# A change to a kernel

A Trainium2 kernel in raw Bass. Each change is traced through the code before it is run; then its result is given, and at the end why.

## The inputs

From the reference program:

~~~python
kernel_name = 'mk_adj_resnorm_d4_adj_r2_9a5f46'
~~~

The reference program's inputs, by name, type and shape:

~~~text
x: float32 [32, 256, 256]
adj: float32 [32, 256, 256]
L0_gnn_W: float32 [256, 256]
L0_gnn_b: float32 [256]
L1_gnn_kernel: float32 [256, 256]
L2_gnn_kernel: float32 [256, 256]
L2_gnn_bias: float32 [256]
L3_gnn_Wv: float32 [256, 256]
L3_gnn_bv: float32 [256]
L3_gnn_aw: float32 [512, 1]
L3_gnn_ab: float32 [1]
L3_gnn_Wk: float32 [3, 256, 256]
L3_gnn_bk: float32 [3, 256]
~~~

## The kernel

This version passes the check below. Parts that the changes do not touch are left out, as marked.

~~~python
from contextlib import ExitStack
import concourse.bass as bass
from concourse import mybir
P = 128
SLOTS = 4
EPS = 1e-5
FP = mybir.dt.float32
FR = mybir.dt.float32r
ALU = mybir.AluOpType
ACT = mybir.ActivationFunctionType
def build(nc, x, xT, adjT, w0, w1, w2, wk, wvT, aw, bv, ab, b0, b2, bk, out):
    B = x.shape[0]
    N = x.shape[2] // 2
    F = N
    GROUPS = B // SLOTS
    C = 2 * N
    FA = F + 2
    with ExitStack() as ctx:
        def sb(name, shape, dt=FP):
            return ctx.enter_context(nc.sbuf_tensor(name, shape, dt))
        def sem(name):
            return ctx.enter_context(nc.semaphore(name))
        def sem4(name):
            return [sem(f"{name}{g}") for g in range(SLOTS)]
        def slots(name, cols, dt=FP):
            return [sb(f"{name}{g}", [P, cols], dt) for g in range(SLOTS)]
        W0 = sb("W0", [P, 2, F])
        W1 = [sb(f"W1_{s}", [P, 2, F], FR) for s in ("hi", "lo")]
        W2 = [sb(f"W2_{s}", [P, 2, F], FR) for s in ("hi", "lo")]
        WA = [sb(f"WA_{s}", [P, 2, FA], FR) for s in ("hi", "lo")]
        WB = [sb(f"WB_{s}", [P, 2, 2 * F], FR) for s in ("hi", "lo")]
# ... lines 32 to 37 left out
        e_const = sb("e_const", [P, 1])
        ab_bc = sb("ab_bc", [P, 1])
        aw_sb = sb("aw_sb", [P, 2, 2])
        bv_sb = sb("bv_sb", [P, 2])
        xT_in = slots("xT_in", C)
# ... lines 43 to 46 left out
        X2 = slots("X2_", C)
        X3 = slots("X3_", C)
        adj_hi, adj_lo = slots("adj_hi", C, FR), slots("adj_lo", C, FR)
        h_hi, h_lo = slots("h_hi", 2 * FA, FR), slots("h_lo", 2 * FA, FR)
        P2 = slots("P2_", 2 * FA)
        nod_hi, nod_lo = slots("nod_hi", C, FR), slots("nod_lo", C, FR)
        fea_hi, fea_lo = slots("fea_hi", C, FR), slots("fea_lo", C, FR)
        tmp = slots("tmp", C)
        P0 = slots("P0_", C)
        P1 = slots("P1_", C)
        stats = slots("stats", 12)
        mv = [slots(f"mv{l}_", 4) for l in range(4)]
        nmean = [slots(f"nmean{l}_", 2) for l in range(4)]
        powin = [slots(f"powin{l}_", 4) for l in range(4)]
        rstd = [slots(f"rstd{l}_", 4) for l in range(4)]
        nmr3 = slots("nmr3_", 2)
        rinv = slots("rinv", 2)
        absum = slots("absum", 2)
        mask = slots("mask", 2)
        logit = slots("logit", 6)
        ring = [ctx.enter_context(nc.psum_tensor(f"ring{g}", [P, C], FP)) for g in range(SLOTS)]
        pair = [ctx.enter_context(nc.psum_tensor(f"pair{i}", [P, 2, 512], FP)) for i in range(2)]
        xT_loaded, adj_loaded = sem4("xT_loaded"), sem4("adj_loaded")
        x_loaded, adj3_loaded = sem4("x_loaded"), sem4("adj3_loaded")
        s1_done, s2_done, s3_done, s4_done = sem("s1_done"), sem("s2_done"), sem4("s3_done"), sem("s4_done")
# ... lines 72 to 76 left out
        h_hi_ready, h_ready = sem("h_hi_ready"), sem("h_ready")
        deg_ready, z0_ready = sem("deg_ready"), sem("z0_ready")
# ... lines 79 to 81 left out
        nm_ready = [sem(f"nm{l}_ready") for l in range(4)]
        pin_ready = [sem(f"pin{l}_ready") for l in range(4)]
        rstd_ready = [sem(f"rstd{l}_ready") for l in range(4)]
        rstdm_ready, nmr3_ready = sem("rstdm_ready"), sem("nmr3_ready")
        x_ready = [sem4(f"x{l}_ready") for l in range(4)]
        x1_hi_ready, x1_lo_ready = sem("x1_hi_ready"), sem("x1_lo_ready")
        absum_ready, mask_ready = sem4("absum_ready"), sem("mask_ready")
# ... lines 89 to 92 left out
        z2_ready = sem("z2_ready")
        x3T_hi_ready, x3T_ready = sem("x3T_hi_ready"), sem("x3T_ready")
        logit_ready, P0_ready = sem("logit_ready"), sem("P0_ready")
        P12_ready, Q_ready = sem("P12_ready"), sem("Q_ready")
# ... lines 97 to 99 left out
        x3_free = sem4("x3_free")
        c_loaded, pool_c, bk_ready = sem("c_loaded"), sem("pool_c"), sem("bk_ready")
        u_done, u_ready, e_const_ready = sem("u_done"), sem("u_ready"), sem("e_const_ready")
        w0_loaded = sem("w0_loaded")
        w_hi_ready, w_ready = sem("w_hi_ready"), sem("w_ready")
        def count(g, k):
            return SLOTS * k + g + 1
        def nodes(tile):
            return tile[:, :].rearrange("p (t f) -> p t f", t=2)
        def diag(tile):
            return tile[:, :].rearrange("p (j c) -> p j c", c=P)[:, 0:4:3, :]
        def mixed(tile):
            return tile[:, :].rearrange("p (t f) -> p t f", t=2)
        u_stage = P1[3][:, 0:4].rearrange("p (t c) -> p t c", t=2)
# ... lines 114 to 119 left out
        C_LOADED = 16 * (len(c_loads) + 4)
        block = ctx.enter_context(nc.Block())
        @block.sync
        def _(sp):
            def graph(dram, g, k):
                return dram[bass.ds(k * SLOTS + g, 1)].rearrange("a p c -> (a p) c")
            def load_xT(g, kn, before=True):
                if before:
                    sp.wait_ge(s1_done, count(g, kn - 1))
                sp.dma_start(xT_in[g][:, :], graph(xT, g, kn)).then_inc(xT_loaded[g], 16)
            def load_x(g, kn, before=True):
                if before:
                    sp.wait_ge(absum_ready[g], kn)
                sp.dma_start(X0[g][:, :], graph(x, g, kn)).then_inc(x_loaded[g], 16)
            def load_adj(g, kn, before=True):
                if before:
                    sp.wait_ge(diag_ready[g], kn)
                sp.dma_start(adj_in[g][:, :], graph(adjT, g, kn)).then_inc(adj_loaded[g], 16)
            def load_adj3(g, k, before=True):
                if before:
                    sp.wait_ge(al_ready[g], k)
                sp.dma_start(adj3_in[g][:, :], graph(adjT, g, k)).then_inc(adj3_loaded[g], 16)
            def store(g, k):
                sp.wait_ge(x_ready[3][g], k + 1)
                sp.dma_start(graph(out, g, k), X3[g][:, :]).then_inc(x3_free[g], 16)
            def iteration(k, left):
                if left >= 2:
                    for g in range(SLOTS):
                        load_xT(g, k + 2)
                if left >= 1:
                    for g in range(SLOTS):
                        load_adj3(g, k + 1)
                if left >= 2:
                    for load in (load_x, load_adj):
                        for g in range(SLOTS):
                            load(g, k + 2)
                for g in range(SLOTS):
                    store(g, k)
            for load in (load_xT, load_adj, load_x, load_adj3):
                for g in range(SLOTS):
                    load(g, 0, before=False)
            for load in (load_xT, load_x, load_adj):
                for g in range(SLOTS):
                    load(g, 1)
            with sp.Fori(0, GROUPS - 2) as k:
                iteration(k, 2)
            iteration(GROUPS - 2, 1)
            iteration(GROUPS - 1, 0)
            for g in range(SLOTS):
                sp.wait_ge(x3_free[g], 16 * GROUPS + 16)
        @block.tensor
        def _(pe):
# ... lines 172 to 179 left out
            def product_whole(dst, lhs, rhs):
                for i, o in enumerate(dst):
                    for t in range(2):
                        last = mm(o, lhs[:, t, i * P:(i + 1) * P], rhs[:, t, :], start=t == 0, stop=t == 1)
                return last
            def cols(parts, g):
                return lambda s, t, i: parts[s][g][:, t * N + i * P:t * N + (i + 1) * P]
            def rows(parts, g):
                return lambda s, t: parts[s][g][:, t * N:(t + 1) * N]
            adj, nod, fea = (adj_hi, adj_lo), (nod_hi, nod_lo), (fea_hi, fea_lo)
            def halves(g):
                return [ring[g][:, 0:N], ring[g][:, N:2 * N]]
            def s1(g, kn, before):
                pe.wait_ge(xT_loaded[g], 16 * kn + 16)
                if before:
                    pe.wait_ge(z2_ready, count(g, kn - 1))
                product_whole(halves(g), nodes(xT_in[g]), W0).then_inc(s1_done, 1)
            def s2(g, kn):
                pe.wait_ge(h_ready, count(g, kn))
                pe.wait_ge(adj_ready, count(g, kn))
                if g >= 2:
                    pe.wait_ge(z0_ready, count(g - 2, kn))
                product([pair[g % 2][:, i, 0:FA] for i in range(2)], cols(adj, g),
                        lambda s, t: mixed((h_hi, h_lo)[s][g])[:, t, :]).then_inc(s2_done, 1)
            def s3(g, kn, before):
                pe.wait_ge(x1_lo_ready, count(g, kn))
                if before:
                    pe.wait_ge(e_ready, count(g, kn - 1))
                product(halves(g), cols(nod, g), rows(adj, g)).then_inc(s3_done[g], 1)
            def s4(g, kn):
                pe.wait_ge(t1_ready, count(g, kn))
                product(halves(g), cols(fea, g), lambda s, t: W1[s][:, t, :]).then_inc(s4_done, 1)
            def s5(g, kn, before):
                pe.wait_ge(xd_lo_ready, count(g, kn))
                pe.wait_ge(diag_ready[g], kn + 1)
                if before:
                    pe.wait_ge(z3_ready, count(g, kn - 1))
                product(halves(g), cols(nod, g), rows(adj, g)).then_inc(s5_done[g], 1)
            def s6(g, k):
                pe.wait_ge(t2_ready, count(g, k))
                product(halves(g), cols(fea, g), lambda s, t: W2[s][:, t, :]).then_inc(s6_done, 1)
            def s7(g, k):
                pe.wait_ge(x_ready[2][g], k + 1)
                for f in range(2):
                    for t in range(2):
                        last = nc.tensor.transpose(ring[g][:, f * N + t * P:f * N + (t + 1) * P],
                                                   nodes(X3[g])[:, t, f * P:(f + 1) * P], ident[:, :])
                last.then_inc(s7_done[g], 1)
            def s8a(g, k, last):
                pe.wait_ge(x3T_ready, count(g, k))
                if g >= 1:
                    pe.wait_ge(P0_ready, count(g - 1, k))
                elif not last:
                    pe.wait_ge(z0_ready, count(2, k + 1))
                product([pair[0][:, i, 0:FA] for i in range(2)], cols(fea, g),
                        lambda s, t: WA[s][:, t, :]).then_inc(s8a_done, 1)
            def s8b(g, k, last):
                if g >= 1:
                    pe.wait_ge(P12_ready, count(g - 1, k))
                elif not last:
                    pe.wait_ge(z0_ready, count(3, k + 1))
                product([pair[1][:, i, :] for i in range(2)], cols(fea, g),
                        lambda s, t: WB[s][:, t, :]).then_inc(s8b_done, 1)
            def s9(g, k):
                pe.wait_ge(logit_ready, count(g, k))
                for t in range(2):
                    last = nc.tensor.transpose(ring[g][:, t * P:(t + 1) * P],
                                               logit[g][:, 4 + t:5 + t].to_broadcast([P, P]), ident[:, :])
                last.then_inc(s9_done, 1)
            def s10(g, k):
# ... lines 250 to 253 left out
                if g >= 2:
                    pe.wait_ge(Q_ready, count(g - 2, k))
                product_whole([pair[g % 2][:, i, 0:FA] for i in range(2)], nodes(tmp[g]), mixed(P2[g])).then_inc(s10_done, 1)
            def s11(g, k, last):
                pe.wait_ge(Q_ready, count(g, k))
                if not last:
                    pe.wait_ge(y_ready[1][g], k + 2)
                product_whole(halves(g), nodes(tmp[g]), nodes(P1[g])).then_inc(s11_done, 1)
            def iteration(k, last):
                n = not last
                for g in range(SLOTS):
                    s6(g, k)
                for g in range(SLOTS if n else 0):
                    s1(g, k + 1, True)
                for i in range(SLOTS + 4):
                    if n and i < SLOTS:
                        s2(i, k + 1)
                    if 1 <= i <= SLOTS:
                        s7(i - 1, k)
                    if i >= 4:
                        s9(i - 4, k)
                    if 3 <= i < SLOTS + 3:
                        s8a(i - 3, k, last)
                        s8b(i - 3, k, last)
                for g in range(SLOTS if n else 0):
                    s3(g, k + 1, True)
                for g in range(SLOTS):
                    s10(g, k)
                for g in range(SLOTS if n else 0):
                    s4(g, k + 1)
                for g in range(SLOTS):
                    s11(g, k, last)
                for g in range(SLOTS if n else 0):
                    s5(g, k + 1, True)
            pe.wait_ge(w0_loaded, 16)
            for g in range(SLOTS):
                s1(g, 0, False)
            pe.wait_ge(c_loaded, C_LOADED)
            for f in range(2):
                for t in range(2):
                    mm(pair[1][:, 0, 2 * f:2 * f + 2], P1[0][:, t * F + f * P:t * F + (f + 1) * P], aw_sb[:, t, :],
                       start=t == 0, stop=t == 1)
            for t in range(2):
                last = mm(pair[1][:, 0, 4:6], bv_sb[:, t:t + 1].to_broadcast([P, P]), aw_sb[:, t, :], start=t == 0, stop=t == 1)
            last.then_inc(u_done, 1)
            pe.wait_ge(w_ready, 1)
            for g in range(SLOTS):
                s2(g, 0)
            for g in range(SLOTS):
                s3(g, 0, False)
            for g in range(SLOTS):
                s4(g, 0)
            for g in range(SLOTS):
                s5(g, 0, False)
            with pe.Fori(0, GROUPS - 1) as k:
                iteration(k, False)
            iteration(GROUPS - 1, True)
        @block.scalar
        def _(act):
            def copy(dst, src):
                return nc.scalar.activation(dst, src, ACT.Copy)
            def h_split(g, kn):
                act.wait_ge(s1_done, count(g, kn))
                copy(mixed(h_hi[g])[:, :, 0:F], nodes(ring[g])).then_inc(h_hi_ready, 1)
            def z0(g, kn):
                act.wait_ge(rinv0_ready, count(g, kn))
                for t in range(2):
                    last = nc.scalar.activation(nodes(X1[g])[:, t, :], pair[g % 2][:, t, 0:F], ACT.Identity,
                                                scale=rinv[g][:, t:t + 1])
                last.then_inc(z0_ready, 1)
            def x1_hi(g, kn):
                act.wait_ge(x_ready[0][g], kn + 1)
                copy(nod_hi[g][:, :], X1[g][:, :]).then_inc(x1_hi_ready, 1)
            def x1_sum(g, kn):
# ... lines 328 to 332 left out
            def adj_split(g, kn):
                act.wait_ge(adj_loaded[g], 16 * kn + 16)
                act.wait_ge(s5_done[g], kn)
                copy(adj_hi[g][:, :], adj_in[g][:, :]).then_inc(adj_hi_ready, 1)
            def from_ring(g, done, k, dst, ready):
                act.wait_ge(done[g], k + 1)
                copy(dst[g][:, :], ring[g][:, :]).then_inc(ready, 1)
            def xd_hi(g, k):
                act.wait_ge(x_ready[1][g], k + 1)
                for t in range(2):
                    last = nc.scalar.activation(nod_hi[g][:, t * F:(t + 1) * F], nodes(X2[g])[:, t, :], ACT.Identity,
                                                scale=rstd[0][g][:, 2 + t:3 + t])
                last.then_inc(xd_hi_ready, 1)
# ... lines 346 to 349 left out
            def p12(g, k):
                act.wait_ge(s8b_done, count(g, k))
                copy(nodes(P1[g]), pair[1][:, :, 0:F])
                copy(mixed(P2[g])[:, :, 0:F], pair[1][:, :, F:2 * F]).then_inc(P12_ready, 1)
            def slope(g, k):
                act.wait_ge(s9_done, count(g, k))
                act.wait_ge(logit_ready, count(g, k))
                for t in range(2):
                    last = nc.scalar.activation(tmp[g][:, t * N:(t + 1) * N], ring[g][:, 0:N], ACT.Identity,
                                                scale=0.2, bias=logit[g][:, 2 + t:3 + t])
                last.then_inc(sl_ready, 1)
            def exp(g, k):
                act.wait_ge(e_ready, count(g, k))
                nc.scalar.activation(tmp[g][:, :], tmp[g][:, :], ACT.Exp).then_inc(ex_ready, 1)
            def norm3(g, k):
                act.wait_ge(nmr3_ready, count(g, k))
                for t in range(2):
                    last = nc.scalar.activation(nodes(X3[g])[:, t, :], nodes(X3[g])[:, t, :], ACT.Identity,
                                                scale=rstd[3][g][:, t:t + 1], bias=nmr3[g][:, t:t + 1])
                last.then_inc(x_ready[3][g], 1)
            def layer1(k):
                for g in range(SLOTS):
                    from_ring(g, s3_done, k, fea_hi, t1_hi_ready)
                    x1_sum(g, k)
                    diag_hi(g, k)
            def layer2_front(k):
                for g in range(SLOTS):
                    xd_hi(g, k)
                for g in range(SLOTS):
                    from_ring(g, s5_done, k, fea_hi, t2_hi_ready)
            def iteration(k, last):
                n = not last
                if n:
                    for g in range(SLOTS):
                        adj_split(g, k + 1)
                    for g in range(SLOTS):
                        h_split(g, k + 1)
                for i in range(SLOTS + 2):
                    if n and i < SLOTS:
                        z0(i, k + 1)
                    if i >= 2:
                        from_ring(i - 2, s7_done, k, fea_hi, x3T_hi_ready)
                for i in range(SLOTS + 1):
                    if i < SLOTS:
                        p12(i, k)
                        if n:
                            x1_hi(i, k + 1)
                        slope(i, k)
                    if i >= 1:
                        exp(i - 1, k)
                if n:
                    layer1(k + 1)
                    layer2_front(k + 1)
                for g in range(SLOTS):
                    norm3(g, k)
            act.dma_start(W0[:, :, :], w0.rearrange("p (t f) -> p t f", t=2)).then_inc(w0_loaded, 16)
            for tile, dram in c_loads:
                act.dma_start(tile[:, :], dram).then_inc(c_loaded, 16)
            act.dma_start(b0_bc[:, :], b0.to_broadcast([P, F])).then_inc(c_loaded, 16)
            act.dma_start(b2_bc[:, :], b2.to_broadcast([P, F])).then_inc(c_loaded, 16)
            act.dma_start(bk_in[:, :], bk.to_broadcast([P, 3 * F])).then_inc(c_loaded, 16)
            act.dma_start(ab_bc[:, :], ab.to_broadcast([P, 1])).then_inc(c_loaded, 16)
            act.wait_ge(c_loaded, C_LOADED)
            act.wait_ge(u_ready, 1)
            for w, columns, stage in staged:
# ... lines 415 to 422 left out
                x1_hi(g, 0)
            layer1(0)
            layer2_front(0)
            with act.Fori(0, GROUPS - 1) as k:
                iteration(k, False)
            iteration(GROUPS - 1, True)
        @block.gpsimd
        def _(pool):
            ts, tt = nc.gpsimd.tensor_scalar, nc.gpsimd.tensor_tensor
            def x_bias(g, kn):
                pool.wait_ge(x_loaded[g], 16 * kn + 16)
                tt(nodes(X0[g]), nodes(X0[g]), b0_bc[:, :].unsqueeze(1).to_broadcast([P, 2, F]), ALU.add).then_inc(xb_ready, 1)
            def adj_low(g, kn):
                pool.wait_ge(adj_hi_ready, count(g, kn))
                tt(adj_lo[g][:, :], adj_in[g][:, :], adj_hi[g][:, :], ALU.subtract).then_inc(adj_ready, 1)
            def x1_lo(g, kn):
                pool.wait_ge(x1_hi_ready, count(g, kn))
                tt(nod_lo[g][:, :], X1[g][:, :], nod_hi[g][:, :], ALU.subtract).then_inc(x1_lo_ready, 1)
            def y0(g, kn):
                pool.wait_ge(xb_ready, count(g, kn))
                pool.wait_ge(z0_ready, count(g, kn))
                tt(X0[g][:, :], X0[g][:, :], X1[g][:, :], ALU.add).then_inc(y_ready[0][g], 1)
            def scales(l, g, k):
                n = 4 if l == 0 else 2
                pool.wait_ge(mv_ready[l], count(g, k))
                tt(powin[l][g][:, 0:2], mv[l][g][:, 1:4:2], eps[:, :], ALU.add).then_inc(pin_ready[l], 1)
                pool.wait_ge(pin_ready[l], count(g, k))
                if l == 0:
                    pool.wait_ge(deg_ready, count(g, k))
                tt(rstd[l][g][:, 0:n], powin[l][g][:, 0:n], minus_half[:, 0:n], ALU.pow).then_inc(rstd_ready[l], 1)
                if l == 1:
                    pool.wait_ge(rstd_ready[l], count(g, k))
                    pool.wait_ge(mask_ready, count(g, k))
                    tt(rstd[l][g][:, 0:2], rstd[l][g][:, 0:2], mask[g][:, :], ALU.mult).then_inc(rstdm_ready, 1)
                if l == 3:
                    pool.wait_ge(rstd_ready[l], count(g, k))
                    pool.wait_ge(nm_ready[l], count(g, k))
                    tt(nmr3[g][:, :], nmean[l][g][:, :], rstd[l][g][:, 0:2], ALU.mult).then_inc(nmr3_ready, 1)
            def norm0(g, k):
                pool.wait_ge(pool_c, 3)
                pool.wait_ge(rstd_ready[0], count(g, k))
                pool.wait_ge(nm_ready[0], count(g, k))
                for t in range(2):
                    last = ts(nodes(X1[g])[:, t, :], nodes(X0[g])[:, t, :], nmean[0][g][:, t:t + 1], rstd[0][g][:, t:t + 1],
                              ALU.add, ALU.mult)
                last.then_inc(x_ready[0][g], 1)
            def alpha(g, k):
                pool.wait_ge(ex_ready, count(g, k))
                pool.wait_ge(adj3_loaded[g], 16 * k + 16)
                tt(tmp[g][:, :], tmp[g][:, :], adj3_in[g][:, :], ALU.mult).then_inc(al_ready[g], 1)
            def diag_sum(g, k):
                pool.wait_ge(adj_ready, count(g, k))
                ident2 = ident[:, :].unsqueeze(1).to_broadcast([P, 2, P])
                tt(diag(adj_in[g]), diag(adj_in[g]), ident2, ALU.add).then_inc(dsum_ready, 1)
            def diag_lo(g, k):
                pool.wait_ge(dhi_ready, count(g, k))
                tt(diag(adj_lo[g]), diag(adj_in[g]), diag(adj_hi[g]), ALU.subtract).then_inc(diag_ready[g], 1)
            def layer0(k):
                for g in range(SLOTS):
                    y0(g, k)
                for g in range(SLOTS):
                    scales(0, g, k)
                    norm0(g, k)
                    x1_lo(g, k)
            def layer1(k):
                for g in range(SLOTS):
                    diag_lo(g, k)
                for g in range(SLOTS):
                    scales(1, g, k)
            def iteration(k, last):
                n = not last
                if n:
                    for g in range(SLOTS - 1):
                        adj_low(g, k + 1)
                for g in range(2):
                    scales(2, g, k)
                if n:
                    adj_low(SLOTS - 1, k + 1)
                    for g in range(2):
                        x_bias(g, k + 1)
                for g in range(2, SLOTS):
                    scales(2, g, k)
                if n:
                    for g in range(2, SLOTS):
                        x_bias(g, k + 1)
                    layer0(k + 1)
                    for g in range(SLOTS):
                        diag_sum(g, k + 1)
                for g in range(SLOTS):
                    alpha(g, k)
                if n:
                    layer1(k + 1)
                for g in range(SLOTS):
                    scales(3, g, k)
            pool.memset(ident[:, :], 0.0).then_inc(pool_c, 1)
            pool.wait_ge(pool_c, 1)
            pool.affine_select(out=ident[:, :], in_=ident[:, :], compare_op=ALU.not_equal, fill=1.0, base=0,
                               pattern=[[-1, P]], channel_multiplier=1).then_inc(pool_c, 1)
            pool.memset(minus_half[:, :], -0.5)
            pool.memset(eps[:, :], EPS).then_inc(pool_c, 1)
            pool.wait_ge(pool_c, 3)
            pool.wait_ge(c_loaded, C_LOADED)
            tt(bk_bc[:, :], bk_in[:, 0:F], bk_in[:, F:2 * F], ALU.add).then_inc(pool_c, 1)
            pool.wait_ge(pool_c, 4)
            tt(bk_bc[:, :], bk_bc[:, :], bk_in[:, 2 * F:3 * F], ALU.add).then_inc(bk_ready, 1)
            for g in range(SLOTS):
                adj_low(g, 0)
            for g in range(SLOTS):
                x_bias(g, 0)
            layer0(0)
            for g in range(SLOTS):
                diag_sum(g, 0)
            layer1(0)
            with pool.Fori(0, GROUPS - 1) as k:
                iteration(k, False)
            iteration(GROUPS - 1, True)
        @block.vector
        def _(dve):
            ts, tt, stt = nc.vector.tensor_scalar, nc.vector.tensor_tensor, nc.vector.scalar_tensor_tensor
            def from_ring(g, hi_ready, k, hi, lo, ready):
                dve.wait_ge(hi_ready, count(g, k))
                tt(lo[g][:, :], ring[g][:, :], hi[g][:, :], ALU.subtract).then_inc(ready, 1)
            def h_low(g, kn):
                dve.wait_ge(h_hi_ready, count(g, kn))
                tt(mixed(h_lo[g])[:, :, 0:F], nodes(ring[g]), mixed(h_hi[g])[:, :, 0:F], ALU.subtract).then_inc(h_ready, 1)
            def statistics(l, g, k, y):
                dve.wait_ge(y_ready[l][g], k + 1)
                for t in range(2):
                    last = nc.vector.bn_stats(stats[g][:, 6 * t:6 * t + 6], nodes(y[g])[:, t, :])
                last.then_inc(st_ready[l], 1)
            def moments(l, g, k, y):
                dve.wait_ge(e_const_ready, 2)
                dve.wait_ge(st_ready[l], count(g, k))
                for t in range(2):
# ... lines 557 to 560 left out
            def sums0(g, kn):
                dve.wait_ge(s2_done, count(g, kn))
                sums = pair[g % 2][:, :, F]
                ts(powin[0][g][:, 2:4], sums, 1.0, None, ALU.add).then_inc(deg_ready, 1)
                nc.vector.reciprocal(rinv[g][:, :], sums).then_inc(rinv0_ready, 1)
            def norm(l, g, k, src, dst, scale_ready):
                if l == 2:
                    dve.wait_ge(x3_free[g], 16 * k + 16)
                dve.wait_ge(scale_ready, count(g, k))
                dve.wait_ge(nm_ready[l], count(g, k))
                for t in range(2):
                    last = ts(nodes(dst[g])[:, t, :], nodes(src[g])[:, t, :], nmean[l][g][:, t:t + 1], rstd[l][g][:, t:t + 1],
                              ALU.add, ALU.mult)
                last.then_inc(x_ready[l][g], 1)
            def layer1_mask(g, kn):
                dve.wait_ge(absum_ready[g], kn + 1)
                ts(mask[g][:, :], absum[g][:, :], 0.0, None, ALU.is_gt).then_inc(mask_ready, 1)
            def y1(g, k):
                dve.wait_ge(s4_done, count(g, k))
                stt(X1[g][:, :], ring[g][:, :], 0.0, X1[g][:, :], ALU.max, ALU.add).then_inc(y_ready[1][g], 1)
            def xd_lo(g, k):
                dve.wait_ge(xd_hi_ready, count(g, k))
                for t in range(2):
                    last = stt(nod_lo[g][:, t * F:(t + 1) * F], nodes(X2[g])[:, t, :], rstd[0][g][:, 2 + t:3 + t],
                               nod_hi[g][:, t * F:(t + 1) * F], ALU.mult, ALU.subtract)
                last.then_inc(xd_lo_ready, 1)
# ... lines 587 to 595 left out
            def p0(g, k):
                dve.wait_ge(s8a_done, count(g, k))
                ts(logit[g][:, 0:2], pair[0][:, :, F], e_const[:, 0:1], None, ALU.add)
                ts(logit[g][:, 2:4], pair[0][:, :, F], e_const[:, 0:1], 0.2, ALU.add, ALU.mult)
                nc.vector.tensor_copy(logit[g][:, 4:6], pair[0][:, :, F + 1]).then_inc(logit_ready, 1)
                tt(nodes(P0[g]), pair[0][:, :, 0:F], bk_bc[:, :].unsqueeze(1).to_broadcast([P, 2, F]), ALU.add).then_inc(P0_ready, 1)
            def leaky(g, k):
                dve.wait_ge(sl_ready, count(g, k))
                for t in range(2):
                    last = stt(tmp[g][:, t * N:(t + 1) * N], ring[g][:, 0:N], logit[g][:, t:t + 1], tmp[g][:, t * N:(t + 1) * N],
                               ALU.add, ALU.max)
                last.then_inc(e_ready, 1)
# ... lines 608 to 623 left out
            def y3(g, k):
                dve.wait_ge(z3_ready, count(g, k))
                stt(X3[g][:, :], P0[g][:, :], 0.0, X3[g][:, :], ALU.max, ALU.add).then_inc(y_ready[3][g], 1)
            def norm_start(l, a, k, y):
                for step in (statistics, moments):
                    for g in (a, a + 1):
                        step(l, g, k, y)
            def layer0(g, k):
                statistics(0, g, k, X0)
                moments(0, g, k, X0)
            def layer1(k):
                for a in (0, 2):
                    for g in (a, a + 1):
                        y1(g, k)
                    norm_start(1, a, k, X1)
                for g in range(SLOTS):
                    norm(1, g, k, X1, X2, rstdm_ready)
            def layer2_middle(g, k):
                from_ring(g, t2_hi_ready, k, fea_hi, fea_lo, t2_ready)
            def iteration(k, last):
                n = not last
                for a in (0, 2):
                    for step in (y2, y2b):
                        for g in (a, a + 1):
                            step(g, k)
                    if a == 2:
                        for g in (0, 1):
                            norm(2, g, k, X2, X3, rstd_ready[2])
                    norm_start(2, a, k, X2)
                for a in (0, 2):
                    if n:
                        h_low(a, k + 1)
                        h_low(a + 1, k + 1)
                    if a == 0:
                        for g in (2, 3):
                            norm(2, g, k, X2, X3, rstd_ready[2])
                for i in range(SLOTS + 2):
                    if n and i < SLOTS:
                        sums0(i, k + 1)
                    if i >= 2:
                        from_ring(i - 2, x3T_hi_ready, k, fea_hi, fea_lo, x3T_ready)
                for g in range(SLOTS):
                    p0(g, k)
                    if n:
                        layer0(g, k + 1)
                    leaky(g, k)
                if n:
                    for g in range(SLOTS):
                        from_ring(g, t1_hi_ready, k + 1, fea_hi, fea_lo, t1_ready)
                    for g in range(SLOTS):
                        layer1_mask(g, k + 1)
                for g in range(SLOTS):
                    q(g, k)
                if n:
                    layer1(k + 1)
                for g in range(SLOTS):
                    z3(g, k)
                    if n:
                        xd_lo(g, k + 1)
                for a in (0, 2):
                    for g in (a, a + 1):
                        if n:
                            layer2_middle(g, k + 1)
                    for g in (a, a + 1):
                        y3(g, k)
                    norm_start(3, a, k, X3)
            for g in range(SLOTS):
                nc.vector.memset(mixed(h_hi[g])[:, :, F:FA].bitcast(FP), 1.0)
                nc.vector.memset(mixed(P2[g])[:, :, F:FA], 1.0)
                nc.vector.memset(mixed(h_lo[g])[:, :, F:FA].bitcast(FP), 0.0).then_inc(x3_free[g], 16)
            dve.wait_ge(u_done, 1)
            dve.wait_ge(c_loaded, C_LOADED)
            nc.vector.tensor_copy(u_stage, pair[1][:, 0, 0:4].rearrange("p (t c) -> p t c", t=2)).then_inc(u_ready, 1)
            ts(e_const[:, :], pair[1][:, 0, 4:5], ab_bc[:, 0:1], None, ALU.add).then_inc(e_const_ready, 1)
            dve.wait_ge(e_const_ready, 1)
            tt(e_const[:, :], pair[1][:, 0, 5:6], e_const[:, :], ALU.add).then_inc(e_const_ready, 1)
            dve.wait_ge(e_const_ready, 2)
            dve.wait_ge(bk_ready, 1)
            dve.wait_ge(w_hi_ready, 1)
            for w, columns, stage in staged:
                last = tt(w[1][:, :, columns], stage, w[0][:, :, columns], ALU.subtract)
# ... lines 705 to 716 left out
                xd_lo(g, 0)
            for g in range(SLOTS):
                layer2_middle(g, 0)
            with dve.Fori(0, GROUPS - 1) as k:
                iteration(k, False)
            iteration(GROUPS - 1, True)
def kernel(x, adj, L0_gnn_W, L0_gnn_b, L1_gnn_kernel, L2_gnn_kernel, L2_gnn_bias, L3_gnn_Wv, L3_gnn_bv, L3_gnn_aw,
           L3_gnn_ab, L3_gnn_Wk, L3_gnn_bk):
    import numpy as np
    import concourse.bacc as bacc
    from concourse.bass_utils import run_bass_kernel_spmd
    B, N, F = x.shape
    C = 2 * N
    def by_feature(w):
        w = np.asarray(w)
        return w.reshape(2, P, -1).transpose(1, 0, 2).reshape(P, -1)
    def nodes_last(a):
        return a.reshape(B, -1, P, 2).transpose(0, 1, 3, 2).reshape(B, -1, N)
    x, adj = np.asarray(x), np.asarray(adj)
    xT = nodes_last(x.transpose(0, 2, 1)).reshape(B, 2, P, N).transpose(0, 2, 1, 3).reshape(B, P, C)
    adjT = nodes_last(adj.transpose(0, 2, 1)).reshape(B, P, C)
    data = {
        "x": x.reshape(B, P, C), "xT": xT, "adjT": adjT,
        "w0": by_feature(L0_gnn_W), "w1": by_feature(L1_gnn_kernel), "w2": by_feature(L2_gnn_kernel),
        "wk": np.stack([by_feature(w) for w in np.asarray(L3_gnn_Wk)]),
        "wvT": by_feature(np.asarray(L3_gnn_Wv).T),
        "aw": by_feature(np.asarray(L3_gnn_aw).reshape(2, F).T), "bv": by_feature(np.asarray(L3_gnn_bv).reshape(F, 1)),
        "ab": np.asarray(L3_gnn_ab).reshape(1, 1), "b0": np.asarray(L0_gnn_b).reshape(1, F),
        "b2": np.asarray(L2_gnn_bias).reshape(1, F), "bk": np.asarray(L3_gnn_bk).reshape(1, 3 * F),
    }
    data = {name: np.ascontiguousarray(a) for name, a in data.items()}
    nc = bacc.Bacc("TRN2", target_bir_lowering=False, num_devices=1)
    drams = {name: nc.dram_tensor(f"{name}_dram", a.shape, mybir.dt.from_np(a.dtype), kind="ExternalInput").ap()
             for name, a in data.items()}
    out = nc.dram_tensor("out_dram", (B, P, C), FP, kind="ExternalOutput").ap()
    build(nc, out=out, **drams)
    result = run_bass_kernel_spmd(nc, [{f"{name}_dram": a for name, a in data.items()}], core_ids=[0])
    return result.results[0]["out_dram"].reshape(B, N, F)
~~~

## The check

Each version is built for the chip and then run in the instruction-level simulator with its race detector on. The run must end, and the outputs must be finite and agree with the reference within bounds. A version can fail by a data race, a semaphore race, a deadlock, NaN or inf, wrong values, a read of memory that it has not written, or a refusal by the build. The simulator fills memory that was never written with NaN and refuses most reads of bytes that still belong to an earlier tile.

## Change 1, to the kernel above

~~~diff
--- before.py
+++ after.py
@@ -59,7 +59,7 @@
         nmean = [slots(f"nmean{l}_", 2) for l in range(4)]
         powin = [slots(f"powin{l}_", 4) for l in range(4)]
         rstd = [slots(f"rstd{l}_", 4) for l in range(4)]
-        nmr3 = slots("nmr3_", 2)
+        nmr = {l: slots(f"nmr{l}_", 2) for l in (2, 3)}
         rinv = slots("rinv", 2)
         absum = slots("absum", 2)
         mask = slots("mask", 2)
@@ -82,7 +82,8 @@
         nm_ready = [sem(f"nm{l}_ready") for l in range(4)]
         pin_ready = [sem(f"pin{l}_ready") for l in range(4)]
         rstd_ready = [sem(f"rstd{l}_ready") for l in range(4)]
-        rstdm_ready, nmr3_ready = sem("rstdm_ready"), sem("nmr3_ready")
+        rstdm_ready = sem("rstdm_ready")
+        nmr_ready = {l: sem(f"nmr{l}_ready") for l in (2, 3)}
         x_ready = [sem4(f"x{l}_ready") for l in range(4)]
         x1_hi_ready, x1_lo_ready = sem("x1_hi_ready"), sem("x1_lo_ready")
         absum_ready, mask_ready = sem4("absum_ready"), sem("mask_ready")
@@ -102,6 +103,8 @@
         u_done, u_ready, e_const_ready = sem("u_done"), sem("u_ready"), sem("e_const_ready")
         w0_loaded = sem("w0_loaded")
         w_hi_ready, w_ready = sem("w_hi_ready"), sem("w_ready")
+        def h_bank(g):
+            return pair[g // 2][:, g % 2, :]
         def count(g, k):
             return SLOTS * k + g + 1
         def nodes(tile):
@@ -191,11 +194,13 @@
                 return [ring[g][:, 0:N], ring[g][:, N:2 * N]]
             def s1(g, kn, before):
                 pe.wait_ge(xT_loaded[g], 16 * kn + 16)
+                if not before and kn == 1:
+                    pe.wait_ge(z0_ready, count(2 + g // 2, 0))
                 if before:
-                    pe.wait_ge(z2_ready, count(g, kn - 1))
-                product_whole(halves(g), nodes(xT_in[g]), W0).then_inc(s1_done, 1)
+                    pe.wait_ge(Q_ready, count(2 + g // 2, kn - 2))
+                product_whole([h_bank(g)[:, 0:N], h_bank(g)[:, N:2 * N]], nodes(xT_in[g]), W0).then_inc(s1_done, 1)
             def s2(g, kn):
-                pe.wait_ge(h_ready, count(g, kn))
+                pe.wait_ge(h_ready, count(min(2 * g + 1, 3), kn))
                 pe.wait_ge(adj_ready, count(g, kn))
                 if g >= 2:
                     pe.wait_ge(z0_ready, count(g - 2, kn))
@@ -259,22 +264,19 @@
                 if not last:
                     pe.wait_ge(y_ready[1][g], k + 2)
                 product_whole(halves(g), nodes(tmp[g]), nodes(P1[g])).then_inc(s11_done, 1)
-            def iteration(k, last):
-                n = not last
+            def iteration(k, left):
+                n, last = left >= 1, left == 0
                 for g in range(SLOTS):
                     s6(g, k)
                 for g in range(SLOTS if n else 0):
-                    s1(g, k + 1, True)
-                for i in range(SLOTS + 4):
-                    if n and i < SLOTS:
-                        s2(i, k + 1)
-                    if 1 <= i <= SLOTS:
-                        s7(i - 1, k)
-                    if i >= 4:
-                        s9(i - 4, k)
-                    if 3 <= i < SLOTS + 3:
-                        s8a(i - 3, k, last)
-                        s8b(i - 3, k, last)
+                    s2(g, k + 1)
+                for i in range(SLOTS + 1):
+                    if i < SLOTS:
+                        s7(i, k)
+                    if i >= 1:
+                        s8a(i - 1, k, last)
+                        s8b(i - 1, k, last)
+                        s9(i - 1, k)
                 for g in range(SLOTS if n else 0):
                     s3(g, k + 1, True)
                 for g in range(SLOTS):
@@ -283,6 +285,8 @@
                     s4(g, k + 1)
                 for g in range(SLOTS):
                     s11(g, k, last)
+                for g in range(SLOTS if left >= 2 else 0):
+                    s1(g, k + 2, True)
                 for g in range(SLOTS if n else 0):
                     s5(g, k + 1, True)
             pe.wait_ge(w0_loaded, 16)
@@ -291,10 +295,10 @@
             pe.wait_ge(c_loaded, C_LOADED)
             for f in range(2):
                 for t in range(2):
-                    mm(pair[1][:, 0, 2 * f:2 * f + 2], P1[0][:, t * F + f * P:t * F + (f + 1) * P], aw_sb[:, t, :],
+                    mm(ring[0][:, 2 * f:2 * f + 2], P1[0][:, t * F + f * P:t * F + (f + 1) * P], aw_sb[:, t, :],
                        start=t == 0, stop=t == 1)
             for t in range(2):
-                last = mm(pair[1][:, 0, 4:6], bv_sb[:, t:t + 1].to_broadcast([P, P]), aw_sb[:, t, :], start=t == 0, stop=t == 1)
+                last = mm(ring[0][:, 4:6], bv_sb[:, t:t + 1].to_broadcast([P, P]), aw_sb[:, t, :], start=t == 0, stop=t == 1)
             last.then_inc(u_done, 1)
             pe.wait_ge(w_ready, 1)
             for g in range(SLOTS):
@@ -304,17 +308,20 @@
             for g in range(SLOTS):
                 s4(g, 0)
             for g in range(SLOTS):
+                s1(g, 1, False)
+            for g in range(SLOTS):
                 s5(g, 0, False)
-            with pe.Fori(0, GROUPS - 1) as k:
-                iteration(k, False)
-            iteration(GROUPS - 1, True)
+            with pe.Fori(0, GROUPS - 2) as k:
+                iteration(k, 2)
+            iteration(GROUPS - 2, 1)
+            iteration(GROUPS - 1, 0)
         @block.scalar
         def _(act):
             def copy(dst, src):
                 return nc.scalar.activation(dst, src, ACT.Copy)
             def h_split(g, kn):
                 act.wait_ge(s1_done, count(g, kn))
-                copy(mixed(h_hi[g])[:, :, 0:F], nodes(ring[g])).then_inc(h_hi_ready, 1)
+                copy(mixed(h_hi[g])[:, :, 0:F], nodes(h_bank(g))).then_inc(h_hi_ready, 1)
             def z0(g, kn):
                 act.wait_ge(rinv0_ready, count(g, kn))
                 for t in range(2):
@@ -361,12 +368,14 @@
             def exp(g, k):
                 act.wait_ge(e_ready, count(g, k))
                 nc.scalar.activation(tmp[g][:, :], tmp[g][:, :], ACT.Exp).then_inc(ex_ready, 1)
-            def norm3(g, k):
-                act.wait_ge(nmr3_ready, count(g, k))
-                for t in range(2):
-                    last = nc.scalar.activation(nodes(X3[g])[:, t, :], nodes(X3[g])[:, t, :], ACT.Identity,
-                                                scale=rstd[3][g][:, t:t + 1], bias=nmr3[g][:, t:t + 1])
-                last.then_inc(x_ready[3][g], 1)
+            def norm(l, g, k, src):
+                act.wait_ge(nmr_ready[l], count(g, k))
+                if l == 2:
+                    act.wait_ge(x3_free[g], 16 * k + 16)
+                for t in range(2):
+                    last = nc.scalar.activation(nodes(X3[g])[:, t, :], nodes(src[g])[:, t, :], ACT.Identity,
+                                                scale=rstd[l][g][:, t:t + 1], bias=nmr[l][g][:, t:t + 1])
+                last.then_inc(x_ready[l][g], 1)
             def layer1(k):
                 for g in range(SLOTS):
                     from_ring(g, s3_done, k, fea_hi, t1_hi_ready)
@@ -377,31 +386,32 @@
                     xd_hi(g, k)
                 for g in range(SLOTS):
                     from_ring(g, s5_done, k, fea_hi, t2_hi_ready)
-            def iteration(k, last):
-                n = not last
+            def iteration(k, left):
+                n = left >= 1
                 if n:
                     for g in range(SLOTS):
                         adj_split(g, k + 1)
-                    for g in range(SLOTS):
                         h_split(g, k + 1)
                 for i in range(SLOTS + 2):
                     if n and i < SLOTS:
                         z0(i, k + 1)
+                    if 1 <= i <= SLOTS:
+                        norm(2, i - 1, k, X2)
                     if i >= 2:
                         from_ring(i - 2, s7_done, k, fea_hi, x3T_hi_ready)
                 for i in range(SLOTS + 1):
                     if i < SLOTS:
                         p12(i, k)
-                        if n:
-                            x1_hi(i, k + 1)
                         slope(i, k)
                     if i >= 1:
+                        if n:
+                            x1_hi(i - 1, k + 1)
                         exp(i - 1, k)
                 if n:
                     layer1(k + 1)
                     layer2_front(k + 1)
                 for g in range(SLOTS):
-                    norm3(g, k)
+                    norm(3, g, k, X3)
             act.dma_start(W0[:, :, :], w0.rearrange("p (t f) -> p t f", t=2)).then_inc(w0_loaded, 16)
             for tile, dram in c_loads:
                 act.dma_start(tile[:, :], dram).then_inc(c_loaded, 16)
@@ -423,9 +433,10 @@
                 x1_hi(g, 0)
             layer1(0)
             layer2_front(0)
-            with act.Fori(0, GROUPS - 1) as k:
-                iteration(k, False)
-            iteration(GROUPS - 1, True)
+            with act.Fori(0, GROUPS - 2) as k:
+                iteration(k, 2)
+            iteration(GROUPS - 2, 1)
+            iteration(GROUPS - 1, 0)
         @block.gpsimd
         def _(pool):
             ts, tt = nc.gpsimd.tensor_scalar, nc.gpsimd.tensor_tensor
@@ -454,10 +465,10 @@
                     pool.wait_ge(rstd_ready[l], count(g, k))
                     pool.wait_ge(mask_ready, count(g, k))
                     tt(rstd[l][g][:, 0:2], rstd[l][g][:, 0:2], mask[g][:, :], ALU.mult).then_inc(rstdm_ready, 1)
-                if l == 3:
+                if l >= 2:
                     pool.wait_ge(rstd_ready[l], count(g, k))
                     pool.wait_ge(nm_ready[l], count(g, k))
-                    tt(nmr3[g][:, :], nmean[l][g][:, :], rstd[l][g][:, 0:2], ALU.mult).then_inc(nmr3_ready, 1)
+                    tt(nmr[l][g][:, :], nmean[l][g][:, :], rstd[l][g][:, 0:2], ALU.mult).then_inc(nmr_ready[l], 1)
             def norm0(g, k):
                 pool.wait_ge(pool_c, 3)
                 pool.wait_ge(rstd_ready[0], count(g, k))
@@ -477,41 +488,39 @@
             def diag_lo(g, k):
                 pool.wait_ge(dhi_ready, count(g, k))
                 tt(diag(adj_lo[g]), diag(adj_in[g]), diag(adj_hi[g]), ALU.subtract).then_inc(diag_ready[g], 1)
-            def layer0(k):
-                for g in range(SLOTS):
-                    y0(g, k)
-                for g in range(SLOTS):
-                    scales(0, g, k)
-                    norm0(g, k)
-                    x1_lo(g, k)
+            def layer0(a, k):
+                for step in (lambda g, k: scales(0, g, k), norm0, x1_lo):
+                    for g in (a, a + 1):
+                        step(g, k)
             def layer1(k):
                 for g in range(SLOTS):
                     diag_lo(g, k)
                 for g in range(SLOTS):
                     scales(1, g, k)
-            def iteration(k, last):
-                n = not last
+            def iteration(k, left):
+                n = left >= 1
                 if n:
-                    for g in range(SLOTS - 1):
+                    for g in range(SLOTS):
                         adj_low(g, k + 1)
-                for g in range(2):
-                    scales(2, g, k)
+                for a in (0, 2):
+                    for g in (a, a + 1):
+                        scales(2, g, k)
+                    if n:
+                        for g in (a, a + 1):
+                            y0(g, k + 1)
                 if n:
-                    adj_low(SLOTS - 1, k + 1)
-                    for g in range(2):
-                        x_bias(g, k + 1)
-                for g in range(2, SLOTS):
-                    scales(2, g, k)
-                if n:
-                    for g in range(2, SLOTS):
-                        x_bias(g, k + 1)
-                    layer0(k + 1)
-                    for g in range(SLOTS):
-                        diag_sum(g, k + 1)
-                for g in range(SLOTS):
+                    layer0(0, k + 1)
+                    alpha(0, k)
+                    layer0(2, k + 1)
+                for g in range(1 if n else 0, SLOTS):
                     alpha(g, k)
                 if n:
+                    for g in range(SLOTS):
+                        diag_sum(g, k + 1)
                     layer1(k + 1)
+                if left >= 2:
+                    for g in range(SLOTS):
+                        x_bias(g, k + 2)
                 for g in range(SLOTS):
                     scales(3, g, k)
             pool.memset(ident[:, :], 0.0).then_inc(pool_c, 1)
@@ -529,13 +538,19 @@
                 adj_low(g, 0)
             for g in range(SLOTS):
                 x_bias(g, 0)
-            layer0(0)
+            for g in range(SLOTS):
+                y0(g, 0)
+            for a in (0, 2):
+                layer0(a, 0)
             for g in range(SLOTS):
                 diag_sum(g, 0)
             layer1(0)
-            with pool.Fori(0, GROUPS - 1) as k:
-                iteration(k, False)
-            iteration(GROUPS - 1, True)
+            for g in range(SLOTS):
+                x_bias(g, 1)
+            with pool.Fori(0, GROUPS - 2) as k:
+                iteration(k, 2)
+            iteration(GROUPS - 2, 1)
+            iteration(GROUPS - 1, 0)
         @block.vector
         def _(dve):
             ts, tt, stt = nc.vector.tensor_scalar, nc.vector.tensor_tensor, nc.vector.scalar_tensor_tensor
@@ -544,7 +559,7 @@
                 tt(lo[g][:, :], ring[g][:, :], hi[g][:, :], ALU.subtract).then_inc(ready, 1)
             def h_low(g, kn):
                 dve.wait_ge(h_hi_ready, count(g, kn))
-                tt(mixed(h_lo[g])[:, :, 0:F], nodes(ring[g]), mixed(h_hi[g])[:, :, 0:F], ALU.subtract).then_inc(h_ready, 1)
+                tt(mixed(h_lo[g])[:, :, 0:F], nodes(h_bank(g)), mixed(h_hi[g])[:, :, 0:F], ALU.subtract).then_inc(h_ready, 1)
             def statistics(l, g, k, y):
                 dve.wait_ge(y_ready[l][g], k + 1)
                 for t in range(2):
@@ -640,33 +655,28 @@
                     norm(1, g, k, X1, X2, rstdm_ready)
             def layer2_middle(g, k):
                 from_ring(g, t2_hi_ready, k, fea_hi, fea_lo, t2_ready)
-            def iteration(k, last):
-                n = not last
+            def iteration(k, left):
+                n = left >= 1
+                if n:
+                    for g in range(SLOTS):
+                        h_low(g, k + 1)
                 for a in (0, 2):
                     for step in (y2, y2b):
                         for g in (a, a + 1):
                             step(g, k)
-                    if a == 2:
-                        for g in (0, 1):
-                            norm(2, g, k, X2, X3, rstd_ready[2])
                     norm_start(2, a, k, X2)
-                for a in (0, 2):
                     if n:
-                        h_low(a, k + 1)
-                        h_low(a + 1, k + 1)
-                    if a == 0:
-                        for g in (2, 3):
-                            norm(2, g, k, X2, X3, rstd_ready[2])
-                for i in range(SLOTS + 2):
-                    if n and i < SLOTS:
-                        sums0(i, k + 1)
-                    if i >= 2:
-                        from_ring(i - 2, x3T_hi_ready, k, fea_hi, fea_lo, x3T_ready)
-                for g in range(SLOTS):
-                    p0(g, k)
+                        for g in (a, a + 1):
+                            sums0(g, k + 1)
+                for i in range(SLOTS):
+                    from_ring(i, x3T_hi_ready, k, fea_hi, fea_lo, x3T_ready)
                     if n:
-                        layer0(g, k + 1)
-                    leaky(g, k)
+                        layer0(i, k + 1)
+                for i in range(SLOTS + 1):
+                    if i < SLOTS:
+                        p0(i, k)
+                    if i >= 1:
+                        leaky(i - 1, k)
                 if n:
                     for g in range(SLOTS):
                         from_ring(g, t1_hi_ready, k + 1, fea_hi, fea_lo, t1_ready)
@@ -682,21 +692,21 @@
                         xd_lo(g, k + 1)
                 for a in (0, 2):
                     for g in (a, a + 1):
+                        y3(g, k)
+                    norm_start(3, a, k, X3)
+                    for g in (a, a + 1):
                         if n:
                             layer2_middle(g, k + 1)
-                    for g in (a, a + 1):
-                        y3(g, k)
-                    norm_start(3, a, k, X3)
             for g in range(SLOTS):
                 nc.vector.memset(mixed(h_hi[g])[:, :, F:FA].bitcast(FP), 1.0)
                 nc.vector.memset(mixed(P2[g])[:, :, F:FA], 1.0)
                 nc.vector.memset(mixed(h_lo[g])[:, :, F:FA].bitcast(FP), 0.0).then_inc(x3_free[g], 16)
             dve.wait_ge(u_done, 1)
             dve.wait_ge(c_loaded, C_LOADED)
-            nc.vector.tensor_copy(u_stage, pair[1][:, 0, 0:4].rearrange("p (t c) -> p t c", t=2)).then_inc(u_ready, 1)
-            ts(e_const[:, :], pair[1][:, 0, 4:5], ab_bc[:, 0:1], None, ALU.add).then_inc(e_const_ready, 1)
+            nc.vector.tensor_copy(u_stage, ring[0][:, 0:4].rearrange("p (t c) -> p t c", t=2)).then_inc(u_ready, 1)
+            ts(e_const[:, :], ring[0][:, 4:5], ab_bc[:, 0:1], None, ALU.add).then_inc(e_const_ready, 1)
             dve.wait_ge(e_const_ready, 1)
-            tt(e_const[:, :], pair[1][:, 0, 5:6], e_const[:, :], ALU.add).then_inc(e_const_ready, 1)
+            tt(e_const[:, :], ring[0][:, 5:6], e_const[:, :], ALU.add).then_inc(e_const_ready, 1)
             dve.wait_ge(e_const_ready, 2)
             dve.wait_ge(bk_ready, 1)
             dve.wait_ge(w_hi_ready, 1)
@@ -717,9 +727,10 @@
                 xd_lo(g, 0)
             for g in range(SLOTS):
                 layer2_middle(g, 0)
-            with dve.Fori(0, GROUPS - 1) as k:
-                iteration(k, False)
-            iteration(GROUPS - 1, True)
+            with dve.Fori(0, GROUPS - 2) as k:
+                iteration(k, 2)
+            iteration(GROUPS - 2, 1)
+            iteration(GROUPS - 1, 0)
 def kernel(x, adj, L0_gnn_W, L0_gnn_b, L1_gnn_kernel, L2_gnn_kernel, L2_gnn_bias, L3_gnn_Wv, L3_gnn_bv, L3_gnn_aw,
            L3_gnn_ab, L3_gnn_Wk, L3_gnn_bk):
     import numpy as np
~~~

### Trace

1. The diff in order, without judgement.
   - `nmr3` becomes `nmr[2]` and `nmr[3]`, and `nmr3_ready` becomes `nmr_ready[2]` and `nmr_ready[3]`. Growth is four [P,2] tiles (32 bytes per partition) and one semaphore.
   - `h_bank(g)` is `pair[g // 2][:, g % 2, :]`: slots 0 and 1 take the two banks of `pair[0]`, slots 2 and 3 those of `pair[1]`.
   - PE `s1` writes `h_bank(g)` with new waits on `z0_ready` or `Q_ready`; `s2` waits for more of `h_ready`.
   - PE `iteration` runs all `s2`, then a new loop over `s7`, `s8a`, `s8b`, `s9`; `s1(g, k + 2)` moves behind `s11`.
   - The preamble products move to `ring[0]`; `s1(g, 1, False)` is added after `s4`.
   - ACT: `h_split` reads `h_bank`; `norm(2, ...)` moves here from DVE; `x1_hi` moves one step later.
   - Pool: `nmr[2]` is computed, `y0` and `layer0` are regrouped, `alpha(0)` is earlier, `x_bias` runs a group ahead.
   - DVE: `h_low` first, `sums0` inside the layer 2 pairs, all four x3T `from_ring` before any `p0`, then `p0`/`leaky` staggered; `y3` before `layer2_middle`.
   - The PE, ACT, Pool and DVE loops run GROUPS - 2 trips plus two tail calls.

2. Does `s2` overwrite h values still unread? `s2(0)` writes both banks of `pair[0]`, holding h of slots 0 and 1. Its wait is `count(min(1, 3), kn)`, at kn=0 value 2, which `h_low(1)` supplies. `s2(1)` waits for 4, which covers slots 2 and 3. Each `h_low` waits for `h_hi_ready`, so the ACT reads precede. `s2(2)` and `s2(3)` also wait for `z0_ready` 1 and 2. The bank reuse holds.

3. Does the early `s1` overwrite live pair data? `s1(g, 1, False)` waits for `z0_ready` 3 for g=0,1 and 4 for g=2,3: the last readers of `pair[0]` and `pair[1]` in group 0. In iteration 0, `s1(g, 2, True)` waits `Q_ready` at `count(2 + g // 2, 0)`, 3 or 4, matching the last `s10` on each pair. A middle trip adds 4 per group to each. At k=GROUPS-2 no further `s1` is issued, and the h for group GROUPS-1 came from trip GROUPS-3. `h_hi` reuse is ordered too: `s1(g, k + 1)` follows `s2(g, k)` on PE, where the Trainium skill states that matmuls complete in program order.

4. Can the preamble use `ring[0]`? Its four `u` columns and two constant columns fit one 2 KiB bank. DVE reads them after `u_done`, ahead of its later `h_low(0, 0)`, and `s2(0, 0)` then waits for `h_ready`. The first later write of `ring[0]`, `s3(0, 0)`, follows that `s2` on PE. `s1` no longer uses `ring[0]`, so it does not collide with these reads.

5. Are the new norm operands available? Pool `scales(2, ...)` waits on `rstd_ready[2]` and `nm_ready[2]`, multiplies nmean by rstd into `nmr[2][g]`, then increments `nmr_ready[2]`. ACT waits on that count and on `x3_free[g]` at 16k+16; at k=0 DVE's memset supplies the 16. The bias equals (negative mean)·rstd, so scale-and-bias replaces add-then-multiply. Pool touches SBUF only, which is legal.

6. Does `x_bias(g, 2)` in Pool trip 0 wait for something behind it? It needs `x_loaded[g]` at 48. SP first needs all `al_ready[g]` at 1, then `absum_ready[g]` at 2. The four `alpha(g, 0)` calls precede `x_bias` on Pool, and the absum work of group 1 is in ACT `layer1(1)`, before `norm(3, ...)`. No `scales(3)` is needed for it.

7. The front of trip k=0: can ACT and DVE reach x3T? PE issues `s6` for four slots, then `s2(0..3, 1)`. DVE does `h_low` for four slots, the layer 2 work of slots 0 and 1, `sums0(0)` and `sums0(1)`, then the same for 2 and 3. ACT does z0(0); z0(1), norm2(0); z0(2), norm2(1), from_ring(0); and so on. `s2(2)` needs z0(0) and `s2(3)` needs z0(1), both ahead of any ACT wait on `s7_done`. ACT's `from_ring(0)` needs only `s7(0)`, whose `x_ready[2][0]` comes from norm2(0) before it. This part advances.

8. Now the new PE loop, by hand at k=0:
   - i=0: `s7(0)`.
   - i=1: `s7(1)`, `s8a(0)`, `s8b(0)`, `s9(0)`.
   - i=2: `s7(2)`, `s8a(1)`, `s8b(1)`, `s9(1)`.
   `s9(0)` opens with `pe.wait_ge(logit_ready, count(g, k))`, value 1. The printed increment of `logit_ready` is the `tensor_copy` in `p0`, on DVE. Which DVE work stands before `p0(0, 0)`?

9. DVE now runs `for i in range(SLOTS): from_ring(i, x3T_hi_ready, k, ...)` with `layer0(i, k + 1)`, and only then the loop starting with `p0(0, k)`. So `p0(0, 0)` stands behind `from_ring(2)`, which waits `x3T_hi_ready` at `count(2, 0)` = 3. ACT supplies the third increment in its `from_ring(2, s7_done, ...)`, which waits `s7_done[2]` at 1. Only `s7(2, 0)` supplies that, at i=2 on PE, behind `s9(0, 0)`.

10. Does some value break the ring? `x3T_hi_ready` can reach 2 from slots 0 and 1, so `s8a(0)` gets its `x3T_ready` of 1 and its `z0_ready` of `count(2, 1)` = 7; `s8b(0)` gets 8. PE therefore comes to `s9(0)` with `logit_ready` at 0. DVE finishes `from_ring(1)` and `layer0(1, 1)` and stops at 3 against 2. ACT stops for `s7_done[2]`. The cycle is PE `s9(0)` → DVE `p0(0)` → DVE `from_ring(2)` → ACT `from_ring(2)` → PE `s7(2)` → PE `s9(0)`. In the old PE loop `s9(0)` came at i=4, after `s7(3)`, which kept this order open. Even without `s9(0)`, `s8a(1)` waits `P0_ready` 1 from the same `p0(0)`, though by then `s7(2)` is issued but `s7(3)` is not, so `from_ring(3)` would block it as well.

11. The remaining places. Moving `x1_hi` behind the slope keeps its `x_ready[0][g]` wait. `y3` before `layer2_middle` has its own `z3_ready` wait. `diag_hi`, `moments`, `product`, `s10`, `x1_sum` and `y2b` are partly left out; none of the edges in the cycle passes through an unseen line.

12. Weighing: the new PSUM sharing closes on `h_ready`, `z0_ready` and `Q_ready`, and no race is found before the stall. The wait cycle depends on queue order alone and forms on every schedule in the first trip, k=0. The forecast is that the run stops there with PE, DVE and ACT waiting on each other.

Verdict before the run: it deadlocks (chance of passing: 2 in 100).

### Result

The version deadlocked.

~~~text
DeadlockException: Deadlock detected!
simulate(): machine quiescent with 26 timeline(s) still parked — deadlock:
  core 0 I-1955: parked on SemWait { wait: SyncWait { sync_type: semaphore, id: 130, ant_name: Some("s7_done2"), wait_mode: sem_ge_reg, wait_value: None, wait_reg: Some("Activation_tmp_1872") }, receive_overhead_ns: 8 }
  core 0 I-2544: parked on SemWait { wait: SyncWait { sync_type: semaphore, id: 199, ant_name: Some("x1_hi_ready"), wait_mode: sem_ge_reg, wait_value: None, wait_reg: Some("Pool_tmp_2457") }, receive_overhead_ns: 35 }
  core 0 I-3232: parked on SemWait { wait: SyncWait { sync_type: semaphore, id: 219, ant_name: Some("x3T_hi_ready"), wait_mode: sem_ge_reg, wait_value: None, wait_reg: Some("DVE_tmp_3169") }, receive_overhead_ns: 7 }
  core 0 I-4000: parked on SemWait { wait: SyncWait { sync_type: semaphore, id: 228, ant_name: Some("al_ready0"), wait_mode: sem_ge_reg, wait_value: None, wait_reg: Some("SP_tmp_97") }, receive_overhead_ns: 0 }
[cut]
~~~

## Trying a fix

Steps 8 to 10 found this: ACT is parked on `s7_done2`, DVE on `x3T_hi_ready`, and PE `s9(0)` closes the ring. Step 10 adds that `s8a(1)` also needs `p0(0)`, so moving `s9` alone falls short. All four `s7` must precede the `s8a`/`s8b`/`s9` sequence. The message is cut.

~~~diff
--- before.py
+++ after.py
@@ -271,11 +271,10 @@
                 for g in range(SLOTS if n else 0):
                     s2(g, k + 1)
-                for i in range(SLOTS + 1):
-                    if i < SLOTS:
-                        s7(i, k)
-                    if i >= 1:
-                        s8a(i - 1, k, last)
-                        s8b(i - 1, k, last)
-                        s9(i - 1, k)
+                for g in range(SLOTS):
+                    s7(g, k)
+                for g in range(SLOTS):
+                    s8a(g, k, last)
+                    s8b(g, k, last)
+                    s9(g, k)
                 for g in range(SLOTS if n else 0):
                     s3(g, k + 1, True)
~~~

The four `s7` need only `x_ready[2]`, which ACT `norm(2, ...)` supplies without `p0`. DVE then finishes all four `from_ring` calls and reaches `p0(0)`, which releases `s9(0)` and `s8a(1)`. `p0(1)` precedes `leaky(0)`, and `s8a(1)` does not need `leaky(0)`. No count or space changes. The remaining risk is a fault that the stall hid, in the regrouped Pool and ACT work or behind left-out lines; it looks modest. Chance of passing: 85 in 100.

The patched version passed the check.

The run confirms that the new PE order removes the stall and that no hidden fault fails this check; the patched version was not run on a chip. The patch cures the cycle but adds more order than needed. "All four `s7` must precede the `s8a`/`s8b`/`s9` sequence" is too strong: only `s9(0)` and what follows need `s7(3)` first. `s8a(0)` and `s8b(0)` could stand before it.

## Why change 1 failed

The deciding rule comes from the code: each queue stops at an unmet `wait_ge`. Before the change the PE loop issued `s9(0)` and `s8a(1)` at i=4, after `s7(3)`, although DVE already did its four x3T splits before `p0`. The Trainium skill's page on debugging hangs names unsatisfiable semaphore waits as a cause of hangs, so a chip would hang too (not run).

The trace in hindsight. The forecast of a deadlock was right, and steps 8 to 10 decided it.

Two slips. Step 1 lists "all four x3T `from_ring` before any `p0`" among the DVE alterations. The old DVE loop already finished all four first; what changed there is that `sums0` left that loop and `layer0` joined it. Step 3 calls the `z0` reads the last of `pair[0]` and `pair[1]` in group 0; they are the last only before `s1(g, 1, False)`, since `p0(g, 0)` and `p12(g, 0)` read the pairs in trip 0.

Step 10's second block at `s8a(1)` is real in the failing order and absent from the patched version.

Step 4 places `h_low(0, 0)`, step 5 takes nmean as negative and step 6 puts the absum work in `layer1(1)`, all resting on left-out lines. The patched version keeps the code of steps 2 to 6 unchanged, and the simulator reported no fault in it.

To carry over. When a queue's loop over slots is shortened or its stages shifted, list what the consumer queue finishes for all slots before it releases the first, and check that the changed queue issues every producer it owes to that work before it waits for that release.
